# A change to a kernel

A Trainium2 kernel in raw Bass. Each change is traced through the code before it is run; then its result is given, and at the end why.

## The inputs

From the reference program:

~~~python
kernel_name = 'mk_gnn_resnorm_d4_gnn_r64_f7ae83'
~~~

The reference program's inputs, by name, type and shape:

~~~text
x: float32 [100000, 128]
src: int32 [50000]
dst: int32 [50000]
edge_attr_3: float32 [50000, 3]
edge_weight: float32 [50000]
L0_gnn_W: float32 [128, 128]
L0_gnn_att: float32 [1, 4, 64]
L0_gnn_bias: float32 [128]
L1_gnn_Wq: float32 [128, 128]
L1_gnn_Wk: float32 [128, 128]
L1_gnn_Wv: float32 [128, 128]
L1_gnn_Wo: float32 [128, 128]
L2_gnn_W0: float32 [128, 128]
L2_gnn_b0: float32 [128]
L2_gnn_W1: float32 [128, 128]
L2_gnn_b1: float32 [128]
L3_gnn_W_up0: float32 [32, 32]
L3_gnn_W_up1: float32 [32, 32]
L3_gnn_mlp_w0: float32 [8, 64]
L3_gnn_mlp_b0: float32 [64]
L3_gnn_mlp_w1: float32 [64, 64]
L3_gnn_mlp_b1: float32 [64]
L3_gnn_mlp_w2: float32 [64, 128]
L3_gnn_mlp_b2: float32 [128]
L3_gnn_W_out0: float32 [64, 32]
L3_gnn_W_out1: float32 [64, 32]
~~~

## The kernel

This version passes the check below. Parts that the changes do not touch are left out, as marked.

~~~python
from contextlib import ExitStack
import concourse.bass as bass
from concourse import mybir
ALU = mybir.AluOpType
ACT = mybir.ActivationFunctionType
F32 = mybir.dt.float32
I32 = mybir.dt.int32
P = 128
N = 100000
E = 50000
D = 128
HEADS = 4
# ... lines 13 to 21 left out
BUFS = 4
ITEMS = NSUPER
EIGHTS = CHUNKS // 8
PER_BUF = [-(-(ITEMS - u) // BUFS) for u in range(BUFS)]
# ... lines 26 to 53 left out
    def sb(name, shape, dtype=F32):
        return ctx.enter_context(nc.sbuf_tensor(f"{stage}_{name}", shape, dtype))
    def ps(name, shape, dtype=F32):
        return ctx.enter_context(nc.psum_tensor(f"{stage}_{name}", shape, dtype))
# ... lines 58 to 83 left out
def wait_item(engine, sems, t, u, back, by=1):
    if not isinstance(t, int) or BUFS * t + u - back >= 0:
        engine.wait_ge(*of_item(sems, t, u, back, by))
def pipeline(engine, *parts, first=0, last=None):
    parts = [(f, lag, more[0] if more else ITEMS) for f, lag, *more in parts]
    latest = max(lag for _, lag, _ in parts)
    last = max(lag + count for _, lag, count in parts) if last is None else last
    whole = min(lag + count for _, lag, count in parts) - 1
    start = max(2 + -(-latest // BUFS), -(-first // BUFS))
    end = min(last, whole) // BUFS
    def slot(t, u):
        for f, lag, count in parts:
            v = u - lag
            if not isinstance(t, int) or 0 <= BUFS * t + v < count:
                f(t + v // BUFS, v % BUFS)
    if end <= start:
        start = end = last // BUFS
    for q in range(first, min(start * BUFS, last)):
        slot(q // BUFS, q % BUFS)
    if end > start:
        with engine.Fori(start, end) as t:
            for u in range(BUFS):
                slot(t, u)
    for q in range(max(first, end * BUFS), last):
        slot(q // BUFS, q % BUFS)
# ... lines 109 to 131 left out
def goes_on(K, t, u, width=4):
# ... lines 133 to 136 left out
def prepare(nc, A, T, K):
    with ExitStack() as ctx:
        sb, ps, sem, sems, owned = stage_makers(nc, ctx, "prep")
# ... lines 140 to 193 left out
        def _(sp):
# ... lines 195 to 223 left out
            for half in range(2):
                rows_of = slice(64 * half, 64 * half + 64)
                sp.dma_start(K["m1"][rows_of, rows_of], A["L3_gnn_mlp_w1"]).then_inc(small_loaded, 16)
                sp.dma_start(K["m2"][rows_of, half, :], A["L3_gnn_mlp_w2"]).then_inc(small_loaded, 16)
                sp.dma_start(K["mb0"][rows_of, :], A["L3_gnn_mlp_b0"].rearrange("(c a) -> c a", a=1)).then_inc(small_loaded, 16)
                sp.dma_start(K["mb1"][rows_of, :], A["L3_gnn_mlp_b1"].rearrange("(c a) -> c a", a=1)).then_inc(small_loaded, 16)
# ... lines 230 to 237 left out
        def _(act):
# ... lines 239 to 246 left out
            for tile, name in [(K["bias0"], "L0_gnn_bias"), (K["b0"], "L2_gnn_b0"), (K["b1"], "L2_gnn_b1"), (K["mb2"], "L3_gnn_mlp_b2")]:
                act.dma_start(tile[:], A[name].rearrange("(a d) -> a d", a=1).broadcast_to([P, D])).then_inc(w_loaded, 16)
# ... lines 249 to 265 left out
        def _(dve):
# ... lines 267 to 272 left out
            dve.memset(K["m1"][:], 0.0)
            dve.memset(K["m2"][:], 0.0)
# ... lines 275 to 296 left out
            def take(first, last):
                for n in range(first, last):
# ... lines 299 to 364 left out
def scores_and_sort(nc, A, T, K):
    with ExitStack() as ctx:
        sb, ps, sem, sems, owned = stage_makers(nc, ctx, "sort")
# ... lines 368 to 431 left out
        def _(dve):
# ... lines 433 to 605 left out
            def shift_x(t, u):
                dve.wait_ge(x_loaded[u], 16 * t + 16)
                dve.tensor_tensor(x[u][:], x[u][:], shift[:].unsqueeze(1).broadcast_to([P, WIDE, D]), ALU.add).then_inc(x_used[u], 1)
# ... lines 609 to 617 left out
            pipeline(dve, (scale_x, 1, WIDES), (shift_x, 0, WIDES))
        @block.tensor
        def _(pe):
            def turn(t, u):
# ... lines 622 to 628 left out
            def score(t, u):
                pe.wait_ge(copied[u], 2 * t + 2)
                wait_item(pe, al_ready, t, u, 1)
                for j in range(4):
                    pe.matmul(sps[:, j, 0:HEADS], xdT[u % 2][:, j, :], K["wa"][:, HEADS:8], start=True, stop=False)
                    mm = pe.matmul(sps[:, j, 0:HEADS], xsT[u % 2][:, j, :], K["wa"][:, 0:HEADS], start=False, stop=True)
                mm.then_inc(scored[u], 1)
            parts = [(score, 2), (turn, 0)]
            place_now = 0
            for n, halves in enumerate(turns):
                upto = TURN_SLOTS[n]
                if upto > place_now:
                    pipeline(pe, *parts, first=place_now, last=upto)
# ... lines 642 to 647 left out
            pipeline(pe, *parts, first=place_now)
        @block.scalar
        def _(act):
            def copy(t, u):
                act.wait_ge(turned[u], t + 1)
                wait_item(act, scored, t, u, 2)
                act.copy(xdT[u % 2][:], tpd[u % 2][:]).then_inc(copied[u], 1)
                act.copy(xsT[u % 2][:], tps[u % 2][:]).then_inc(copied[u], 1)
            def take(t, u):
                act.wait_ge(scored[u], t + 1)
                wait_item(act, al_stored, t, u, 4, 16)
                act.copy(al[u][:], sps[:, :, 0:HEADS]).then_inc(al_ready[u], 1)
            def root(t, u):
                act.wait_ge(norm["stats_ready"][u], t + 1)
                wait_item(act, ratio, t, u, 4)
                act.activation(norm["sd"][u][:], norm["mv"][u][:, :, 1], ACT.Sqrt, bias=K["quarter_eps2"][:, 0:1],
                               scale=(1.0 + EPS / 4.0) / D).then_inc(norm["root_ready"][u], 1)
                act.activation(sd1[u][:], norm["mv"][u][:, :, 1], ACT.Sqrt, bias=K["eps"][:, 0:1], scale=1.0 / D).then_inc(second_root[u], 1)
            act.wait_ge(o_zeroed, 2)
            pipeline(act, (lambda t, u: norm_apply(norm, act, t, u, o_stored), BEFORE + 1, WIDES), (root, BEFORE, WIDES),
                     (take, 2), (copy, 1))
        @block.sync
        def _(sp):
# ... lines 671 to 691 left out
            pipeline(sp, *parts, first=0, last=SORTED_SLOT)
# ... lines 693 to 695 left out
            pipeline(sp, *parts, first=SORTED_SLOT)
# ... lines 697 to 699 left out
            for u in range(BUFS):
                sp.wait_ge(xd_stored[u], 16 * PER_BUF[u])
                sp.wait_ge(al_stored[u], 16 * PER_BUF[u])
# ... lines 703 to 708 left out
def segment_tiles(sb, name, heads):
# ... lines 710 to 712 left out
    for row in ("first", "end", "full", "link", "neglink", "a", "nega", "arev", "linkn", "b", "c"):
# ... lines 714 to 724 left out
def turn_by_tensor(pe, turner, ident, first=0, last=None):
    for n in range(first, len(turner["turns"]) if last is None else last):
        pe.wait_ge(turner["ready"], n + 1)
        pe.transpose(turner["out"][:], turner["scr"][:], ident[:]).then_inc(turner["done"], 1)
def find_segments(dve, link, turner, seg, ids):
# ... lines 730 to 739 left out
    for col, row in [(ids[:, 0:1], seg["r_first"]), (ids[:, F - 1:F], seg["r_end"]), (seg["fullcol"][:], seg["r_full"])]:
        turn_by_vector(dve, turner, lambda scr: dve.tensor_copy(scr[:, 0:H], col.broadcast_to([P, H])))
# ... lines 742 to 794 left out
def gat_softmax(nc, A, T, K):
    with ExitStack() as ctx:
        sb, ps, sem, sems, owned = stage_makers(nc, ctx, "gsm")
# ... lines 798 to 841 left out
        def _(pool):
# ... lines 843 to 858 left out
            for u in range(BUFS):
                pool.wait_ge(scattered[u], 64 * PER_BUF[u])
        @block.sync
        def _(sp):
# ... lines 863 to 870 left out
            for g in range(8):
                chunks = T["ew"].rearrange("a (t g i) -> a g t i", g=8, i=P)[:, g]
                sp.dma_start(K["emb"][NB * g:NB * (g + 1)].rearrange("p (t i) -> p t i", i=P), chunks.broadcast_to([NB, EIGHTS, P])).then_inc(ew_loaded, 16)
            for g in range(8):
                sp.dma_start(K["m0g"][NB * g:NB * (g + 1), g // 2, 64 * (g % 2):64 * (g % 2) + 64], A["L3_gnn_mlp_w0"]).then_inc(w_loaded, 16)
# ... lines 876 to 892 left out
            pipeline(sp, (load_x, 0, HALVES), (store_z, 3, HALVES), (store_o, 5, HALVES))
# ... lines 894 to 899 left out
        def _(act):
            def copy(t, u):
                act.wait_ge(turned[u], t + 1)
                wait_item(act, z_made, t, u, 2)
                act.copy(xT[u % 2][:], tp[u % 2][:]).then_inc(copied[u], 1)
            def relu(t, u):
                act.wait_ge(z_made[u], t + 1)
                wait_item(act, multiplied, t, u, 4)
                act.activation(zT[u][:].rearrange("p j i -> p (j i)"), zp[u % 2][:], ACT.Relu, bias=K["b0col"][:, 0:1]).then_inc(z_ready[u], 1)
            def copy_z(t, u):
                act.wait_ge(multiplied[u], t + 1)
                wait_item(act, z_stored, t, u, 4, 16)
                act.copy(z[u][:], hp[u % 2][:]).then_inc(z_copied[u], 1)
            def root(t, u):
                act.wait_ge(norm["stats_ready"][u], t + 1)
                wait_item(act, ratio, t, u, 4)
                act.activation(norm["sd"][u][:], norm["mv"][u][:, :, 1], ACT.Sqrt, bias=K["eps2"][:, 0:1],
                               scale=(1.0 + EPS) / D).then_inc(norm["root_ready"][u], 1)
                act.activation(sd1[u][:], norm["mv"][u][:, :, 1], ACT.Sqrt, bias=K["eps"][:, 0:1], scale=1.0 / D).then_inc(second_root[u], 1)
# ... lines 919 to 921 left out
            parts = [(apply, 4, HALVES), (root, 3, HALVES), (copy_z, 2, HALVES), (relu, 1, HALVES), (copy, 0, HALVES)]
            act.wait_ge(o_zeroed, BUFS)
            pipeline(act, *parts, last=SPLIT)
            act.wait_ge(clipped, 1)
            act.activation(flat, flat, ACT.Square, bias=center[0:rows_r, 0:1], scale=float(NB - 1)).then_inc(squared, 1)
# ... lines 927 to 933 left out
            pipeline(act, *parts, first=SPLIT)
        @block.vector
        def _(dve):
# ... lines 937 to 947 left out
            dve.memset(K["m0g"][:], 0.0).then_inc(w_zero, 1)
# ... lines 949 to 959 left out
            def add(t, u):
# ... lines 961 to 964 left out
                dve.tensor_tensor(bp[:], hp[u % 2][:], K["b1"][:].unsqueeze(1).broadcast_to([P, 4, D]), ALU.add).then_inc(biased[u], 1)
# ... lines 966 to 979 left out
            pipeline(dve, *parts, last=SPLIT)
# ... lines 981 to 991 left out
            for u in range(BUFS):
                dve.wait_ge(gathered[u], 64 * PER_BUF[u])
# ... lines 994 to 1013 left out
            pipeline(dve, *parts, first=SPLIT)
        @block.tensor
        def _(pe):
            def turn(t, u):
# ... lines 1018 to 1022 left out
            def first(t, u):
# ... lines 1024 to 1026 left out
            def second(t, u):
                pe.wait_ge(z_ready[u], t + 1)
                wait_item(pe, biased, t, u, 2)
                for j in range(4):
                    mm = pe.matmul(hp[u % 2][:, j, :], zT[u][:, j, :], K["w1"][:], start=True, stop=True)
                mm.then_inc(multiplied[u], 1)
            parts = [(second, 2, HALVES), (first, 1, HALVES), (turn, 0, HALVES)]
            turn_by_tensor(pe, turner, K["ident"], last=EARLY_TURNS)
            pipeline(pe, *parts, last=SPLIT)
            turn_by_tensor(pe, turner, K["ident"], first=EARLY_TURNS)
            pipeline(pe, *parts, first=SPLIT)
    end_stage(nc, owned)
def gat_sums(nc, A, T, K):
    with ExitStack() as ctx:
        sb, ps, sem, sems, owned = stage_makers(nc, ctx, "gsu")
# ... lines 1042 to 1060 left out
        def _(sp):
            full, tail = E // CHUNKS, E % CHUNKS
            first, even = 96, full // 16 * 16
            sp.dma_start(raw[0:first].rearrange("p f h -> p (f h)"),
                         T["alpha"][0:first * CHUNKS, :].rearrange("(p f) h -> p (f h)", f=CHUNKS)).then_inc(loaded, 16)
            sp.wait_ge(raw_zero, 1)
            sp.dma_start(raw[first:even].rearrange("p f h -> p (f h)"),
                         T["alpha"][first * CHUNKS:even * CHUNKS, :].rearrange("(p f) h -> p (f h)", f=CHUNKS)).then_inc(loaded, 16)
# ... lines 1069 to 1125 left out
        def _(act):
            act.activation(warm[:], K["one"][:], ACT.Sqrt)
            act.wait_ge(totals_ready, 1)
            act.activation(roots[:], v[:, HEADS, :], ACT.Sqrt, bias=K["one"][:, 0:1]).then_inc(line_ready, 1)
            for h in range(1, HEADS + 2, 2):
                act.wait_ge(rows_turned, h + 1)
                act.copy(K["totB"][:, h, :].rearrange("p (r b) -> p b r", b=4), turned[1][:, :, 0:quarter]).then_inc(taken_by_act, 1)
            act.wait_ge(rows_taken, HEADS // 2 + 1)
            act.activation(K["dsqrtB"][:], K["totB"][:, HEADS, :], ACT.Sqrt, bias=K["one"][:, 0:1]).then_inc(roots_ready, 1)
# ... lines 1135 to 1145 left out
def norm_of(sb, sems, eps, y, o, width=G, root_degree=None, bufs=BUFS, ps=None):
# ... lines 1147 to 1187 left out
def norm_root(norm, act, t, u, bias=None):
    act.wait_ge(norm["stats_ready"][u], t + 1)
    act.activation(norm["sd"][u][:], norm["var"][u], ACT.Sqrt, bias=(bias or norm["eps"])[:, 0:1], scale=1.0 / D).then_inc(norm["root_ready"][u], 1)
# ... lines 1191 to 1206 left out
def norm_apply(norm, act, t, u, stored, by=16):
    act.wait_ge(norm["scale_ready"][u], t + 1)
    wait_item(act, stored, t, u, norm["bufs"], by)
    for g in range(norm["width"]):
        ac = act.activation(norm["o"][u][:, g, :], norm["y"][u][:, g, :], ACT.Identity,
                            bias=norm["nb"][u][:, g:g + 1], scale=norm["rs"][u][:, g:g + 1])
    ac.then_inc(norm["normed"][u], 1)
def first_layer(nc, A, T, K):
    with ExitStack() as ctx:
        sb, ps, sem, sems, owned = stage_makers(nc, ctx, "l0")
        x = [sb(f"x{u}", [P, G, D]) for u in range(BUFS)]
        xT = [sb(f"xT{v}", [P, G, P]) for v in range(2)]
        y = [sb(f"y{u}", [P, G, D]) for u in range(BUFS)]
        o = [sb(f"o{u}", [P, G, ROW1]) for u in range(BUFS)]
        tp = ps("tp", [P, G, P])
        hp = [ps(f"hp{v}", [P, G, D]) for v in range(2)]
        loaded, turned, copied, multiplied = sems("loaded"), sems("turned"), sems("copied"), sems("multiplied")
        shifted, scaled, summed, stored, o_set = sems("shifted"), sems("scaled"), sems("summed"), sems("stored"), sem("o_set")
        norm = norm_of(sb, sems, K["eps"], y, [tile[:, :, 0:D] for tile in o], width=G, ps=ps)
        block = ctx.enter_context(nc.Block())
        @block.sync
        def _(sp):
            def load(t, u):
                wait_item(sp, summed, t, u, 4)
                sp.dma_start(as_tile_rows(x[u][:]), tile_rows(T["xdst"], t, u, G)).then_inc(loaded[u], 16)
            def store(t, u):
                sp.wait_ge(norm["normed"][u], t + 1)
                sp.dma_start(tile_rows(T["t12"][0:EP], t, u, G), as_tile_rows(o[u][:])).then_inc(stored[u], 16)
            pipeline(sp, (load, 0, EIGHTS), (store, 6, EIGHTS))
            for u in range(BUFS):
                sp.wait_ge(stored[u], 16 * per_buf(EIGHTS)[u])
        @block.gpsimd
        def _(pool):
            def shift(t, u):
                pool.wait_ge(turned[u], t + 1)
                pool.tensor_tensor(x[u][:], x[u][:], K["bias0"][:].unsqueeze(1).broadcast_to([P, G, D]), ALU.add).then_inc(shifted[u], 1)
            def add(t, u):
                pool.wait_ge(shifted[u], t + 1)
                pool.wait_ge(scaled[u], t + 1)
                pool.tensor_tensor(y[u][:], y[u][:], x[u][:], ALU.add).then_inc(summed[u], 1)
            pipeline(pool, (add, 3, EIGHTS), (shift, 1, EIGHTS))
        @block.tensor
        def _(pe):
            def turn(t, u):
                pe.wait_ge(loaded[u], 16 * t + 16)
                wait_item(pe, copied, t, u, 1)
                for j in range(G):
                    tr = pe.transpose(tp[:, j, :], x[u][:, j, :], K["ident"][:])
                tr.then_inc(turned[u], 1)
            def multiply(t, u):
                pe.wait_ge(copied[u], t + 1)
                wait_item(pe, scaled, t, u, 2)
                for j in range(G):
                    mm = pe.matmul(hp[u % 2][:, j, :], xT[u % 2][:, j, :], K["wh"][:], start=True, stop=True)
                mm.then_inc(multiplied[u], 1)
            pipeline(pe, (multiply, 1, EIGHTS), (turn, 0, EIGHTS))
        @block.scalar
        def _(act):
            def copy(t, u):
                act.wait_ge(turned[u], t + 1)
                wait_item(act, multiplied, t, u, 2)
                act.copy(xT[u % 2][:], tp[:]).then_inc(copied[u], 1)
            act.wait_ge(o_set, BUFS)
            pipeline(act, (copy, 0, EIGHTS), (lambda t, u: norm_root(norm, act, t, u), 4, EIGHTS), (lambda t, u: norm_apply(norm, act, t, u, stored), 5, EIGHTS))
        @block.vector
        def _(dve):
            def scale(t, u):
                dve.wait_ge(multiplied[u], t + 1)
                wait_item(dve, norm["normed"], t, u, 4)
                dve.tensor_tensor(y[u][:].rearrange("p j (a c) -> p j a c", a=HEADS),
                                  hp[u % 2][:].rearrange("p j (a c) -> p j a c", a=HEADS),
                                  eight_each(K["totB"], t, u)[:, 0:HEADS].rearrange("p a j -> p j a").unsqueeze(3).broadcast_to([P, G, HEADS, HC]),
                                  ALU.mult).then_inc(scaled[u], 1)
            def measure(t, u):
                dve.wait_ge(summed[u], t + 1)
                norm_measure(norm, dve, t, u)
            for u in range(BUFS):
                dve.memset(o[u][:, :, D:ROW1], 1.0).then_inc(o_set, 1)
            pipeline(dve, (measure, 4, EIGHTS), (scale, 2, EIGHTS), (lambda t, u: norm_scale(norm, dve, t, u), 4, EIGHTS))
    end_stage(nc, owned)
def attention_scores(nc, A, T, K):
    with ExitStack() as ctx:
        sb, ps, sem, sems, owned = stage_makers(nc, ctx, "asc")
        xs = [sb(f"xs{u}", [P, 4, ROW1]) for u in range(BUFS)]
        xd = [sb(f"xd{u}", [P, 4, D]) for u in range(BUFS)]
        xdT = [sb(f"xdT{v}", [P, 4, P]) for v in range(2)]
        prod = [sb(f"prod{u}", [P, 4, D]) for u in range(BUFS)]
# ... lines 1294 to 1306 stand in the diff
        wp_ready, w_ready, w_stored = sems("wp_ready"), sems("w_ready"), sems("w_stored")
        all_scored, scores_turned, rows_ready, rows_stored = sem("all_scored"), sem("scores_turned"), sem("rows_ready"), sem("rows_stored")
        block = ctx.enter_context(nc.Block())
        @block.gpsimd
        def _(pool):
            for q in range(ITEMS):
                t, u = q // BUFS, q % BUFS
                wait_item(pool, kept, t, u, 4)
                wait_item(pool, stored, t, u, 4, 16)
                for j in range(4):
                    c = 4 * q + j
                    pool.indirect_dma_start(xs[u][:, j, :], None, T["t12"][0:EP + N],
                                            bass.IndirectOffsetOnAxis(K["idx_a"][:, c:c + 1], 0)).then_inc(gathered[u], 16)
        @block.sync
        def _(sp):
            def store(t, u):
                sp.wait_ge(gathered[u], 64 * t + 64)
                sp.dma_start(tile_rows(T["xsrc"], t, u), as_tile_rows(xs[u][:])).then_inc(stored[u], 16)
            def load(t, u):
                wait_item(sp, turned, t, u, 4)
                sp.dma_start(xd[u][:], part_rows(T["t12"][0:EP], t, u)).then_inc(loaded[u], 16)
# ... lines 1328 to 1334 stand in the diff
            for u in range(BUFS):
                sp.wait_ge(stored[u], 16 * PER_BUF[u])
                sp.wait_ge(w_stored[u], 16 * PER_BUF[u])
        @block.tensor
        def _(pe):
            def turn(t, u):
                pe.wait_ge(loaded[u], 16 * t + 16)
                wait_item(pe, copied, t, u, 2)
                for j in range(4):
                    tr = pe.transpose(tp[u % 2][:, j, :], xd[u][:, j, :], K["ident"][:])
                tr.then_inc(turned[u], 1)
            def multiply(t, u):
                pe.wait_ge(copied[u], t + 1)
                wait_item(pe, dotted, t, u, 2)
                for j in range(4):
# ... lines 1350 to 1372 stand in the diff
        @block.scalar
        def _(act):
            def copy(t, u):
                act.wait_ge(turned[u], t + 1)
                wait_item(act, multiplied, t, u, 2)
# ... lines 1378 to 1390 stand in the diff
                dve.wait_ge(multiplied[u], t + 1)
                dve.wait_ge(gathered[u], 64 * t + 64)
                for j in range(4):
                    dt = dve.tensor_tensor_reduce(prod[u][:, j, :], qp[u % 2][:, j, :], xs[u][:, j, 0:D], 1.0, 0.0, ALU.mult, ALU.add,
                                                  four_scores[u][:, j:j + 1])
                dt.then_inc(dotted[u], 1)
                dve.wait_ge(dotted[u], t + 1)
                dve.tensor_copy(four(K["kB"], t, u), xs[u][:, :, D])
                dve.tensor_tensor(four(scores, t, u), four_scores[u][:], xs[u][:, :, D], ALU.mult).then_inc(kept[u], 1)
# ... lines 1400 to 1407 stand in the diff
            dve.wait_ge(scores_turned, 1)
            dve.tensor_copy(rows[0:CHUNKS // 4], sT[0:CHUNKS // 4]).then_inc(rows_ready, 1)
    end_stage(nc, owned)
def attention_softmax(nc, A, T, K):
    with ExitStack() as ctx:
        sb, ps, sem, sems, owned = stage_makers(nc, ctx, "asm")
        e = sb("e", [P, CHUNKS])
        run = sb("run", [P, CHUNKS])
        top = sb("top", [P, CHUNKS])
        tot = sb("tot", [P, CHUNKS])
        rows = sb("rows", [P, 4, P])
        wp = ps("wp", [P, 4, P])
        turner = turner_of(sb, ps, sem)
        loaded, chain_v, shifted, ex_ready = sem("loaded"), sem("chain_v"), sem("shifted"), sem("ex_ready")
        w_ready, w_stored, rows_loaded, rows_turned = sem("w_ready"), sem("w_stored"), sem("rows_loaded"), sem("rows_turned")
        cont_loaded = sem("cont_loaded")
        block = ctx.enter_context(nc.Block())
        quarter = CHUNKS // 4
        @block.sync
        def _(sp):
            sp.dma_start(e[:], T["w"].rearrange("(p f) -> p f", f=CHUNKS)).then_inc(loaded, 16)
            sp.wait_ge(w_ready, 1)
            sp.dma_start(T["w"].rearrange("(p f) -> p f", f=CHUNKS), e[:]).then_inc(w_stored, 16)
            sp.wait_ge(w_stored, 16)
            sp.dma_start(rows[0:quarter].rearrange("p b i -> p (b i)"), T["w"].rearrange("(r f) -> r f", f=4 * P)).then_inc(rows_loaded, 16)
            sp.wait_ge(cont_loaded, 16)
        @block.scalar
        def _(act):
            act.wait_ge(loaded, 16)
            act.dma_start(K["cont"][:], T["cont"][0:1, 0:EP].broadcast_to([P, EP])).then_inc(cont_loaded, 16)
            act.wait_ge(shifted, 1)
            act.activation(e[:], e[:], ACT.Exp).then_inc(ex_ready, 1)
        @block.vector
        def _(dve):
            link = chain_of(dve, chain_v)
            link(dve.memset(turner["scr"][:], 0.0))
            link(dve.memset(rows[:], 0.0))
            dve.wait_ge(loaded, 16)
            segment_scan(dve, link, turner, K["seg"], "max", run[:].unsqueeze(1), e[:].unsqueeze(1))
            segment_scan(dve, link, turner, K["seg"], "fill", top[:].unsqueeze(1), run[:].unsqueeze(1))
            dve.tensor_tensor(e[:], e[:], top[:], ALU.subtract).then_inc(shifted, 1)
            dve.wait_ge(ex_ready, 1)
            segment_scan(dve, link, turner, K["seg"], "sum", run[:].unsqueeze(1), e[:].unsqueeze(1))
            segment_scan(dve, link, turner, K["seg"], "fill", tot[:].unsqueeze(1), run[:].unsqueeze(1))
            link(dve.reciprocal(top[:], tot[:]))
            dve.tensor_tensor(e[:], e[:], top[:], ALU.mult).then_inc(w_ready, 1)
            dve.wait_ge(rows_turned, 1)
            link(dve.tensor_copy(K["wB"][:].rearrange("p (r b) -> p b r", b=4), wp[:, :, 0:quarter]))
            link(dve.tensor_tensor(K["wB"][:], K["wB"][:], K["kB"][:], ALU.mult))
        @block.tensor
        def _(pe):
            turn_by_tensor(pe, turner, K["ident"])
            pe.wait_ge(rows_loaded, 16)
            for b in range(4):
                tr = pe.transpose(wp[:, b, :], rows[:, b, :], K["ident"][:])
            tr.then_inc(rows_turned, 1)
    end_stage(nc, owned)
def second_layer(nc, A, T, K):
    with ExitStack() as ctx:
        sb, ps, sem, sems, owned = stage_makers(nc, ctx, "ats")
        xs = [sb(f"xs{u}", [P, G, ROW1]) for u in range(BUFS)]
        xw = [sb(f"xw{u}", [P, G, D]) for u in range(BUFS)]
        own = [sb(f"own{u}", [P, G, ROW1]) for u in range(BUFS)]
        sc = [sb(f"sc{u}", [P, G * P]) for u in range(BUFS)]
        y = [sb(f"y{u}", [P, G, D]) for u in range(BUFS)]
        o = [sb(f"o{v}", [P, G, ROW1]) for v in range(2)]
        tp = [ps(f"tp{v}", [P, G, P]) for v in range(2)]
        hp = ps("hp", [P, G, D])
        xs_loaded, own_loaded, weighted = sems("xs_loaded"), sems("own_loaded"), sems("weighted")
        turned, scanned, multiplied, summed = sems("turned"), sems("scanned"), sems("multiplied"), sems("summed")
        stored, o_set, zero_set = sems("stored"), sem("o_set"), sem("zero_set")
        applied, taken = sems("applied"), sems("taken")
        norm = norm_of(sb, sems, K["quarter_eps"], y, [tile[:, :, 0:D] for tile in o] * 2, width=G, bufs=2, ps=ps)
        block = ctx.enter_context(nc.Block())
        @block.sync
        def _(sp):
            def load_xs(t, u):
                wait_item(sp, weighted, t, u, 4)
                sp.dma_start(as_tile_rows(xs[u][:]), tile_rows(T["xsrc"], t, u, G)).then_inc(xs_loaded[u], 16)
            def load_own(t, u):
                wait_item(sp, summed, t, u, 4)
                sp.dma_start(as_tile_rows(own[u][:]), tile_rows(T["t12"][0:EP], t, u, G)).then_inc(own_loaded[u], 16)
            def store(t, u):
                sp.wait_ge(applied[u], t + 1)
                sp.dma_start(tile_rows(T["t12"][T12_Z:T12_Z + EP], t, u, G), as_tile_rows(o[u % 2][:])).then_inc(stored[u], 16)
            pipeline(sp, (load_xs, 0, EIGHTS), (load_own, 3, EIGHTS), (store, 8, EIGHTS))
# ... lines 1494 to 1496 left out
        def _(pool):
            def weight(t, u):
                pool.wait_ge(xs_loaded[u], 16 * t + 16)
                wait_item(pool, turned, t, u, 4)
                pool.tensor_tensor(xw[u][:], xs[u][:, :, 0:D], eight(K["wB"], t, u).unsqueeze(2).broadcast_to([P, G, D]), ALU.mult).then_inc(weighted[u], 1)
# ... lines 1502 to 1505 left out
            pipeline(pool, (add, 4, EIGHTS), (weight, 0, EIGHTS))
        @block.tensor
        def _(pe):
            def turn(t, u):
# ... lines 1510 to 1514 left out
            def multiply(t, u):
                pe.wait_ge(scanned[u], t + 1)
                wait_item(pe, taken, t, u, 1)
                for j in range(G):
                    mm = pe.matmul(hp[:, j, :], sc[u][:, j * P:(j + 1) * P], K["wvo"][:], start=True, stop=True)
                mm.then_inc(multiplied[u], 1)
            pipeline(pe, (multiply, 3, EIGHTS), (turn, 1, EIGHTS))
        @block.scalar
        def _(act):
            def apply(t, u):
                act.wait_ge(norm["scale_ready"][u], t + 1)
                wait_item(act, stored, t, u, 2, 16)
                for j in range(G):
                    ac = act.activation(o[u % 2][:, j, 0:D], y[u][:, j, :], ACT.Identity, bias=norm["nb"][u][:, j:j + 1], scale=norm["rs"][u][:, j:j + 1])
                ac.then_inc(applied[u], 1)
            def take(t, u):
                act.wait_ge(multiplied[u], t + 1)
                wait_item(act, applied, t, u, 4)
                act.copy(y[u][:], hp[:]).then_inc(taken[u], 1)
            act.wait_ge(o_set, 2)
            pipeline(act, (take, 4, EIGHTS), (lambda t, u: norm_root(norm, act, t, u), 5, EIGHTS), (apply, 6, EIGHTS))
        @block.vector
        def _(dve):
# ... lines 1538 to 1554 left out
            pipeline(dve, (measure, 5, EIGHTS), (scan, 2, EIGHTS), (scale, 5, EIGHTS))
    end_stage(nc, owned)
def gcn_first(nc, A, T, K):
    with ExitStack() as ctx:
        sb, ps, sem, sems, owned = stage_makers(nc, ctx, "gs0")
# ... lines 1560 to 1584 left out
        def _(sp):
            def load(t, u):
# ... lines 1587 to 1589 left out
            def load_line(t, u):
                wait_item(sp, taken, t, u, 4)
                roots = T["droot"][bass.ds(4 * BUFS * t + 4 * u, 4), :].rearrange("(a c) p -> a (c p)", a=1)
                sp.dma_start(line[u][:], roots.broadcast_to([P, 4 * P])).then_inc(line_loaded[u], 16)
            def store(t, u):
                sp.wait_ge(ready[u], t + 1)
                sp.dma_start(tile_rows(T["z1"][0:EP], t, u), as_tile_rows(o[u][:])).then_inc(stored[u], 16)
            pipeline(sp, (load, 0), (load_line, 1), (store, 9))
            for u in range(BUFS):
                sp.wait_ge(stored[u], 16 * PER_BUF[u])
        @block.tensor
        def _(pe):
            def turn(t, u):
# ... lines 1603 to 1612 left out
            def multiply(t, u):
                pe.wait_ge(z_ready[u], t + 1)
                wait_item(pe, ready, t, u, 2)
                for j in range(4):
                    mm = pe.matmul(hp[u % 2][:, j, :], zT[u][:, j * P:(j + 1) * P], K["w1"][:], start=True, stop=True)
                mm.then_inc(multiplied[u], 1)
            pipeline(pe, (multiply, 5), (lift, 2), (turn, 0))
        @block.scalar
        def _(act):
# ... lines 1622 to 1631 left out
            pipeline(act, (scale, 6), (activate, 4))
        @block.vector
        def _(dve):
# ... lines 1635 to 1649 left out
            pipeline(dve, (scan, 1), (take, 3))
    end_stage(nc, owned)
def gcn_second(nc, A, T, K):
    with ExitStack() as ctx:
        sb, ps, sem, sems, owned = stage_makers(nc, ctx, "gs1")
# ... lines 1655 to 1681 left out
        def _(sp):
# ... lines 1683 to 1694 left out
            def store(t, u):
                sp.wait_ge(norm["normed"][u], t + 1)
                sp.dma_start(tile_rows(T["x3"][0:EP], t, u), as_tile_rows(o[u][:])).then_inc(stored[u], 16)
            pipeline(sp, (load_own, 0), (load_root, 1), (load_x, 3), (store, 9))
            for u in range(BUFS):
                sp.wait_ge(stored[u], 16 * PER_BUF[u])
        @block.tensor
        def _(pe):
            def turn(t, u):
# ... lines 1704 to 1709 left out
            def multiply(t, u):
# ... lines 1711 to 1714 left out
                for j in range(4):
                    mm = pe.matmul(hp[u % 2][:, j, :], lhsT=sc[u][:, j * P:(j + 1) * P], rhs=K["ident"][:], start=False, stop=(j == 3), is_transpose=True)
                mm.then_inc(multiplied[u], 1)
            pe.wait_ge(blocks_set, 64)
            pipeline(pe, (multiply, 2), (turn, 0))
        @block.scalar
        def _(act):
# ... lines 1722 to 1728 left out
            pipeline(act, (lambda t, u: norm_root(norm, act, t, u, bias=K["zero"]), 5), (lift, 3), (lambda t, u: norm_apply(norm, act, t, u, stored), 6))
        @block.vector
        def _(dve):
# ... lines 1732 to 1750 left out
            pipeline(dve, (scan, 1), (add, 4), (lambda t, u: norm_scale(norm, dve, t, u), 5))
    end_stage(nc, owned)
def final_edges(nc, A, T, K):
    parts = 2
    with ExitStack() as ctx:
        sb, ps, sem, sems, owned = stage_makers(nc, ctx, "mss")
# ... lines 1757 to 1780 left out
        def _(sp):
            def load(t, u):
# ... lines 1783 to 1787 left out
            pipeline(sp, (load, 0), (load_y, 7))
        @block.gpsimd
        def _(pool):
# ... lines 1791 to 1806 left out
            for u in range(BUFS):
                pool.wait_ge(scattered[u], 64 * PER_BUF[u])
        @block.tensor
        def _(pe):
# ... lines 1811 to 1816 left out
            def project(t, u):
                pe.wait_ge(x_copied[u], t + 1)
                wait_item(pe, msg_ready, t, u, 2)
                for j in range(4):
                    mm = pe.matmul(up[u % 2][:, j, :], xsT[u % 2][:, j, :], K["wup"][:], start=True, stop=True)
                mm.then_inc(up_ready[u], 1)
# ... lines 1823 to 1829 left out
            def reduce(t, u):
                pe.wait_ge(msg_copied[u], t + 1)
                wait_item(pe, scanned, t, u, 1)
                for a in range(parts):
                    mm = pe.matmul(rp[:], K["wout"][:, a, :], mT[u % 2][:, a, :], start=(a == 0), stop=(a == parts - 1))
                mm.then_inc(reduced_t[u], 1)
# ... lines 1836 to 1841 left out
            pipeline(pe, (turn_x, 1), (turn_back, 9), (project, 3), (reduce, 7), (turn_sums, 5))
        @block.scalar
        def _(act):
# ... lines 1845 to 1850 left out
            def copy_x(t, u):
                act.wait_ge(x_turned[u], t + 1)
                wait_item(act, up_ready, t, u, 2)
                act.copy(xsT[u % 2][:], xtp[:]).then_inc(x_copied[u], 1)
            def copy_msg(t, u):
                act.wait_ge(sums_turned[u], t + 1)
                wait_item(act, reduced_t, t, u, 2)
                for a in range(parts):
                    ac = act.copy(mT[u % 2][:, a, :], tp[:, a].rearrange("p j i -> p (j i)"))
                ac.then_inc(msg_copied[u], 1)
            pipeline(act, (copy_x, 2), (copy_msg, 6), (lambda t, u: norm_root(norm, act, t, u), 11), (scale_x, 0),
                     (lambda t, u: norm_apply(norm, act, t, u, scattered, 64), 12))
        @block.vector
        def _(dve):
            def messages(t, u):
# ... lines 1866 to 1874 left out
                axes = K["rhatB"][:, :, bass.ds(4 * BUFS * t + 4 * u, 4)].rearrange("p c j -> p j c").unsqueeze(3).broadcast_to([P, 4, 3, MUL])
                dve.tensor_tensor(m[:, :, 0], w[:, :, 0], v[:, :, 0], ALU.mult)
                link(dve.tensor_tensor(scaled[:], w[:, :, 1], v[:, :, 0], ALU.mult))
                dve.tensor_tensor(m[:, :, 2:5], scaled[:].unsqueeze(2).broadcast_to([P, 4, 3, MUL]), axes, ALU.mult)
                dve.tensor_tensor(m[:, :, 5:8], w[:, :, 2].unsqueeze(2).broadcast_to([P, 4, 3, MUL]), v[:, :, 1:4], ALU.mult)
# ... lines 1880 to 1898 left out
            pipeline(dve, (scan, 8), (messages, 4), (combine, 10), (lambda t, u: norm_scale(norm, dve, t, u), 11))
    end_stage(nc, owned)
def radial_block(K, t, u):
    return K["emb"][:, bass.ds(t * (BUFS // 2 * P) + u // 2 * P, P)]
# ... lines 1903 to 1922 left out
def kept(sb):
    K = {}
# ... lines 1925 to 1930 left out
    K["bias0"], K["b0"], K["b1"], K["mb2"] = [sb(n, for_weights) for n in ("bias0", "b0", "b1", "mb2")]
    K["m1"], K["m2"] = sb("m1", for_weights), sb("m2", [P, 2, D])
    for n in ("mb0", "mb1", "eps", "one", "zero", "quarter_eps2", "quarter_eps", "eps2", "b0col"):
        K[n] = sb(n, [P, 1])
    for n in ("dstB", "lastB", "ids", "dinvB", "dinv2B", "dsqrtB", "dlastB", "dlast2B", "degepsB", "wB", "kB"):
        K[n] = sb(n, [P, CHUNKS])
    K["rhatB"] = sb("rhatB", [P, 3, CHUNKS])
    for n in ("src_idx", "dst_idx", "scat_idx", "idx_a", "idx_b"):
        K[n] = sb(n, [P, CHUNKS], I32)
# ... lines 1940 to 1942 left out
def build(nc, A, out, stop=99, shown=()):
# ... lines 1944 to 1946 left out
    with ExitStack() as ctx:
        sb = stage_makers(nc, ctx, "kept")[0]
        K = kept(sb)
        radial = ExitStack()
        for stage in STAGES[:stop]:
            if stage is gat_softmax:
                sb_radial = stage_makers(nc, radial, "kept")[0]
                K["m0g"] = sb_radial("m0g", [P, 4, P])
# ... lines 1955 to 1981 left out
~~~

## The check

Each version is built for the chip and then run in the instruction-level simulator with its race detector on. The run must end, and the outputs must be finite and agree with the reference within bounds. A version can fail by a data race, a semaphore race, a deadlock, NaN or inf, wrong values, a read of memory that it has not written, or a refusal by the build. The simulator fills memory that was never written with NaN and refuses most reads of bytes that still belong to an earlier tile. The race detector takes semaphore waits and drains, with what follows from them, as order. Queue order serves between TensorE's matmuls and transposes, except in the row-tile case below; on another engine it does not order a compute instruction's write after an earlier compute instruction's read, whatever the distance. It also counts as data races, when nothing orders them, two engines on one PSUM bank and 32-partition quadrant, reads included; two matmuls from different row tiles of one tiling mode into one bank and quadrant; and two Pool instructions in which different Q7 cores both read or both write the same 16 partitions, the cores being counted from each operand's start partition. A wait on an engine's compute instruction covers its earlier compute instructions. Most reads of SBUF or PSUM bytes last written under another tensor's name are refused, padding included.

## Change 1, to the kernel above

~~~diff
--- before.py
+++ after.py
@@ -1294,13 +1294,14 @@
         four_scores = [sb(f"fs{u}", [P, 4]) for u in range(BUFS)]
         scores = sb("scores", [P, CHUNKS])
         rows = sb("rows", [P, 4, P])
-        h1 = [sb(f"h1{v}", [P, 2, P]) for v in range(2)]
-        h2 = [sb(f"h2{v}", [P, 2, P]) for v in range(2)]
+        h1 = [sb(f"h1{u}", [P, 2, P]) for u in range(BUFS)]
+        h2 = [sb(f"h2{u}", [P, 2, P]) for u in range(BUFS)]
         w = [sb(f"w{u}", [P, 4, D]) for u in range(BUFS)]
         tp = [ps(f"tp{v}", [P, 4, P]) for v in range(2)]
         qp = [ps(f"qp{v}", [P, 4, D]) for v in range(2)]
-        hp1, hp2, wp = ps("hp1", [P, 4, P]), ps("hp2", [P, 4, P]), ps("wp", [P, 4, D])
-        sT = ps("sT", [P, 4, P])
+        hp1, hp2 = ps("hp1", [P, 2, 2, P]), ps("hp2", [P, 2, 2, P])
+        wp = [ps(f"wp{v}", [P, 4, D]) for v in range(2)]
+        sT = wp[0]
         loaded, gathered, turned, copied = sems("loaded"), sems("gathered"), sems("turned"), sems("copied")
         multiplied, dotted, kept, stored = sems("multiplied"), sems("dotted"), sems("kept"), sems("stored")
         h1_ready, h1_done, h2_ready, h2_done = sems("h1_ready"), sems("h1_done"), sems("h2_ready"), sems("h2_done")
@@ -1328,7 +1329,7 @@
             def store_w(t, u):
                 sp.wait_ge(w_ready[u], t + 1)
                 sp.dma_start(tile_rows(T["radial"], t, u), as_tile_rows(w[u][:])).then_inc(w_stored[u], 16)
-            pipeline(sp, (load, 0), (store_w, 4), (store, 3))
+            pipeline(sp, (load, 0), (store_w, 6), (store, 3))
             sp.wait_ge(rows_ready, 1)
             sp.dma_start(T["w"].rearrange("(r f) -> r f", f=4 * P), rows[0:CHUNKS // 4].rearrange("p b i -> p (b i)")).then_inc(rows_stored, 16)
             sp.wait_ge(rows_stored, 16)
@@ -1350,23 +1351,25 @@
                     mm = pe.matmul(qp[u % 2][:, j, :], xdT[u % 2][:, j, :], K["wqk"][:], start=True, stop=True)
                 mm.then_inc(multiplied[u], 1)
             def first(t, u):
-                wait_item(pe, h1_done, t, u, 1)
+                wait_item(pe, h1_done, t, u, 2)
                 for pair in range(2):
-                    mm = pe.matmul(hp1[:, pair, :], K["m0g"][:, 2 * (u % 2) + pair, :], radial_block(K, t, u), start=True, stop=True)
+                    mm = pe.matmul(hp1[:, u % 2, pair, :], K["m0g"][:, 2 * (u % 2) + pair, :], radial_block(K, t, u), start=True, stop=True)
                 mm.then_inc(h1_ready[u], 1)
             def second(t, u):
                 pe.wait_ge(h1_done[u], t + 1)
-                wait_item(pe, h2_done, t, u, 1)
-                pe.matmul(hp2[:, 0:2, :].rearrange("p j i -> p (j i)"), K["m1"][:], h1[u % 2][:].rearrange("p j i -> p (j i)"),
+                wait_item(pe, h2_done, t, u, 2)
+                pe.matmul(hp2[:, u % 2].rearrange("p j i -> p (j i)"), K["m1"][:], h1[u][:].rearrange("p j i -> p (j i)"),
                           start=True, stop=True).then_inc(h2_ready[u], 1)
             def third(t, u):
                 pe.wait_ge(h2_done[u], t + 1)
-                wait_item(pe, w_ready, t, u, 1)
+                wait_item(pe, w_ready, t, u, 2)
                 for pair in range(2):
-                    mm = pe.matmul(wp[:, 2 * pair:2 * pair + 2, :], h2[u % 2][:, pair, :], K["m2"][:], start=True, stop=True)
+                    mm = pe.matmul(wp[u % 2][:, 2 * pair:2 * pair + 2, :], h2[u][:, pair, :], K["m2"][:], start=True, stop=True)
                 mm.then_inc(wp_ready[u], 1)
-            pipeline(pe, (third, 2), (second, 1), (multiply, 2), (first, 0), (turn, 0))
+            pipeline(pe, (third, 4), (second, 2), (multiply, 2), (first, 0), (turn, 0))
             pe.wait_ge(all_scored, 1)
+            for v in range(BUFS):
+                pe.wait_ge(w_ready[v], PER_BUF[v])
             for b in range(4):
                 tr = pe.transpose(sT[0:CHUNKS // 4, b, :], scores[:].rearrange("p (r b) -> p b r", b=4)[:, b, :], K["ident"][:])
             tr.then_inc(scores_turned, 1)
@@ -1378,13 +1381,13 @@
                 act.copy(xdT[u % 2][:], tp[u % 2][:]).then_inc(copied[u], 1)
             def first(t, u):
                 act.wait_ge(h1_ready[u], t + 1)
-                wait_item(act, h2_ready, t, u, 2)
-                act.activation(h1[u % 2][:], hp1[:, 0:2, :], ACT.Silu, bias=K["mb0"][:, 0:1]).then_inc(h1_done[u], 1)
+                wait_item(act, h2_ready, t, u, 4)
+                act.activation(h1[u][:], hp1[:, u % 2], ACT.Silu, bias=K["mb0"][:, 0:1]).then_inc(h1_done[u], 1)
             def second(t, u):
                 act.wait_ge(h2_ready[u], t + 1)
-                wait_item(act, wp_ready, t, u, 2)
-                act.activation(h2[u % 2][:], hp2[:, 0:2, :], ACT.Silu, bias=K["mb1"][:, 0:1]).then_inc(h2_done[u], 1)
-            pipeline(act, (second, 1), (first, 0), (copy, 1))
+                wait_item(act, wp_ready, t, u, 4)
+                act.activation(h2[u][:], hp2[:, u % 2], ACT.Silu, bias=K["mb1"][:, 0:1]).then_inc(h2_done[u], 1)
+            pipeline(act, (second, 2), (copy, 0), (first, 0))
         @block.vector
         def _(dve):
             def dot(t, u):
@@ -1400,8 +1403,8 @@
             def keep(t, u):
                 dve.wait_ge(wp_ready[u], t + 1)
                 wait_item(dve, w_stored, t, u, 4, 16)
-                dve.tensor_tensor(w[u][:], wp[:], K["mb2"][:].unsqueeze(1).broadcast_to([P, 4, D]), ALU.add).then_inc(w_ready[u], 1)
-            pipeline(dve, (keep, 2), (dot, 2))
+                dve.tensor_tensor(w[u][:], wp[u % 2][:], K["mb2"][:].unsqueeze(1).broadcast_to([P, 4, D]), ALU.add).then_inc(w_ready[u], 1)
+            pipeline(dve, (keep, 4), (dot, 2))
             for u in range(BUFS):
                 dve.wait_ge(kept[u], PER_BUF[u])
             dve.sem_inc(all_scored, 1)
~~~

### Trace

Step 1. The diff, hunk by hunk.
- Tiles: `h1` and `h2` go from 2 to `BUFS` = 4 copies of `[P, 2, P]`. `hp1` and `hp2` become `[P, 2, 2, P]`. `wp` becomes a list of two `[P, 4, D]` tiles, and `sT` becomes another name for `wp[0]`.
- Sync queue: `store_w` goes from lag 4 to lag 6.
- Tensor queue: `first`, `second` and `third` wait with `back` 2 instead of 1 on `h1_done`, `h2_done` and `w_ready`. Their outputs are indexed by `u % 2`, and `h1`/`h2` by `u`. `third` moves to lag 4 and `second` to lag 2. Four waits on `w_ready` come before the final transposes.
- Scalar queue: `first` and `second` wait with `back` 4. `second` moves to lag 2, and `copy` moves from lag 1 to lag 0, ahead of `first`.
- Vector queue: `keep` reads `wp[u % 2]` and moves to lag 4.

Step 2. Space. `P` and `D` are 128. Each of `tp0`, `tp1`, `qp0`, `qp1`, `hp1`, `hp2`, `wp0`, `wp1` holds 512 fp32 = 2048 bytes per partition, which is one bank. That makes 8 banks, and the Trainium skill's PSUM page gives 8 per partition. The old list was also 2+2+1+1+1+1 = 8. In SBUF, `h1` and `h2` add four tiles of 1 KiB per partition, so growth is 4 KiB; the total cannot be formed from the printed lines.

Step 3. Operands. `first` writes `hp1[:, u % 2, pair, :]`, 128 columns. `second` writes `hp2[:, u % 2]` as 256 columns, matching the 256 columns of `h1[u]`. `third` writes 256 columns of `wp[u % 2]`. Each stays inside one bank. Each `start=True` matmul stands alone, so clearing written bits across the bank loses no partial sum. The scalar reads have shape `[P, 2, P]`, equal to `h1[u]` and `h2[u]`. All legal.

Step 4. SBUF reuse of `h1` and `h2`. Scalar `first` for item 4 writes `h1[0]`, last read by tensor `second` of item 0. `wait_item(act, h2_ready, t, u, 4)` waits for that item's increment. Scalar `second` for item 4 writes `h2[0]`, read by `third` of item 0, and `wait_item(act, wp_ready, t, u, 4)` covers it. These lines close the reuse on the SBUF side.

Step 5. The `hp1` bank. Before the change, `first` for item q waited on `h1_done` of item q-1, so the tensor engine never wrote the bank while the scalar engine read it. Now the two halves are used alternately, but both lie in the same 2 KiB bank: half 0 is bytes 0 to 1023, half 1 is bytes 1024 to 2047. The question is whether anything else keeps the write of item q away from the read of item q-1.

First trips on the tensor queue, `pipeline(pe, (third, 4), (second, 2), (multiply, 2), (first, 0), (turn, 0))`:
- Slot 0: `first(0)` writes half 0 and increments `h1_ready[0]`; then `turn(0)`.
- Slot 1: `first(1)`. Its `wait_item` has 1 - 2 < 0, so no wait is issued. It writes half 1. Then `turn(1)`.

On the scalar queue, slot 0 runs `copy(0)` and then `first(0)`, which waits `h1_ready[0]` >= 1 and reads half 0. `copy(0)` waits on `turned[0]`, incremented by `turn(0)`, which precedes the tensor engine's `first(1)`. Nothing makes the scalar read wait for `first(1)` to finish, and nothing makes `first(1)` wait for `h1_done[0]`. `turn(1)` waits only on `loaded[1]`, and comes after `first(1)` in any case. The two accesses to one bank are unordered.

Step 6. A middle trip, slot q = 40. Tensor waits before `first(40)`:
- `third(36)`: `h2_done` of 36, `w_ready` of 34.
- `second(38)`: `h1_done` of 38, `h2_done` of 36.
- `multiply(38)`: `copied` of 38, `dotted` of 36.
- `first(40)`: `h1_done` of 38.

The latest scalar instruction covered is `first(38)`. Scalar `copy(39)` and `first(39)` come later on that queue, and no wait names them. In the other direction, scalar `first(39)` waits on `h1_ready` of 39 and `h2_ready` of 35, and `copy(39)` before it on `turned` of 39 and `multiplied` of 37. All of these are met before `first(40)` completes. So the write of `hp1[:, 0]` for item 40 and the read of `hp1[:, 1]` for item 39 are unordered, over all 128 partitions and so all four quadrants. Disjoint columns do not help: the Trainium skill's PSUM page says a different address in the same bank and quadrant still collides, and the check counts two engines on one bank and quadrant as a data race.

Step 7. The `hp2` bank has the same shape. At slot 40, tensor `second(38)` writes half 0. Its waits give `h1_done` of 38 and `h2_done` of 36. Scalar `first(38)` is at scalar slot 38, whose `second` is `second(36)`. Scalar `second(37)`, which reads half 1, is at scalar slot 39 and not covered. It waits on `h2_ready` of 37, already incremented, and not on 38. This is a second unordered pair.

Step 8. The `wp` tiles. `third(q)` writes `wp[u % 2]` and `keep(q-1)` reads the other tile, in another bank. `keep(q-2)` is closed by `wait_item(pe, w_ready, t, u, 2)`. The final transposes into `sT` = `wp[0]` follow `pe.wait_ge(w_ready[v], PER_BUF[v])` for all four buffers, so every `keep` has read. The copy to `rows` waits on `scores_turned`. This place is sound.

Step 9. Could a deadlock come earlier? Tensor slot s needs scalar work up to slot s-2, since `h1_done` and `copied` of s-2 come from there. It needs vector work up to slot s-2 (`w_ready` of s-6, `dotted` of s-4). Scalar slot s-2 needs tensor slot s-2 at most: `h2_ready` of s-4, `turned` and `h1_ready` of s-2. Vector slot s-2 needs `wp_ready` of s-6 and `multiplied` of s-4, both tensor slot s-2. `keep(s-6)` needs `w_stored` of s-10, sync slot s-4. Sync `store_w(s-6)` at slot s needs vector slot s-2. Every edge points backwards, so no cycle forms. Each semaphore still has one incrementing engine or queue, with waits at the same counts per buffer.

Step 10. Weighing. Legality, bank count and progress raise no fault in the printed lines. The unordered pair on the `hp1` bank exists from items 0 and 1 onwards, and `hp2` repeats it two slots later. Splitting one bank into two halves while relaxing the wait to two items gives tensor writes and scalar reads on one bank and quadrant with no order. The forecast is a data race reported as a PSUM bank conflict, on `hp1` first.

Verdict before the run: it fails with a data race (chance of passing: 4 in 100).

### Result

The version failed with a data race.

~~~text
PsumBankConflict: PSUM bank conflict (core 0): Activation READ(asc_hp1) and the earlier PE WRITE(asc_hp1) both use PSUM bank 4, partitions 0-31, and nothing orders them: the earlier instruction is PE instruction #4311 and engine Activation is only synchronized with PE instructions through #4309.
Prior Instruction I-14798 :  PE Matmult out=[dt.float32@asc_hp1_set+384:[[512, 128], [1, 128]]] in=[dt.float32@kept_emb_set:[[6272, 128], [1, 128]], dt.float32@kept_m0g_set+384:[[512, 128], [1, 128]]] start_tensor_calc=True stop_tensor_calc=True tile_size=(128, 128) tile_position=(0, 0)  update:S[asc_h1_ready1]++1
Current Instruction I-15217 : ACT Activation wait:S[asc_h1_ready0]>=1 out=[dt.float32@asc_h10_set:[[256, 128], [1, 256]]] in=[dt.float32@asc_hp1_set:[[512, 128], [1, 256]], dt.float32@kept_mb0_set:[[1, 128], [1, 1]], 1, 0] func=ActivationFunctionType.Silu  update:S[asc_h1_done0]++1
~~~

## Trying a fix

Steps 5 to 7 found it: PE #4311 is item 1's second matmul into `asc_hp1`; Activation, reading item 0, is ordered only through #4309, the end of `turn(0)`. A repair must separate neighbouring items by bank, for `hp2` too, with all eight banks already taken.

~~~diff
--- before.py
+++ after.py
@@ -1300,5 +1300,5 @@
         tp = [ps(f"tp{v}", [P, 4, P]) for v in range(2)]
         qp = [ps(f"qp{v}", [P, 4, D]) for v in range(2)]
-        hp1, hp2 = ps("hp1", [P, 2, 2, P]), ps("hp2", [P, 2, 2, P])
+        hp = [ps(f"hp{v}", [P, 2, 2, P]) for v in range(2)]
         wp = [ps(f"wp{v}", [P, 4, D]) for v in range(2)]
         sT = wp[0]
@@ -1354,10 +1354,10 @@
                 wait_item(pe, h1_done, t, u, 2)
                 for pair in range(2):
-                    mm = pe.matmul(hp1[:, u % 2, pair, :], K["m0g"][:, 2 * (u % 2) + pair, :], radial_block(K, t, u), start=True, stop=True)
+                    mm = pe.matmul(hp[u % 2][:, 0, pair, :], K["m0g"][:, 2 * (u % 2) + pair, :], radial_block(K, t, u), start=True, stop=True)
                 mm.then_inc(h1_ready[u], 1)
             def second(t, u):
                 pe.wait_ge(h1_done[u], t + 1)
                 wait_item(pe, h2_done, t, u, 2)
-                pe.matmul(hp2[:, u % 2].rearrange("p j i -> p (j i)"), K["m1"][:], h1[u][:].rearrange("p j i -> p (j i)"),
+                pe.matmul(hp[u % 2][:, 1].rearrange("p j i -> p (j i)"), K["m1"][:], h1[u][:].rearrange("p j i -> p (j i)"),
                           start=True, stop=True).then_inc(h2_ready[u], 1)
             def third(t, u):
@@ -1367,5 +1367,5 @@
                     mm = pe.matmul(wp[u % 2][:, 2 * pair:2 * pair + 2, :], h2[u][:, pair, :], K["m2"][:], start=True, stop=True)
                 mm.then_inc(wp_ready[u], 1)
-            pipeline(pe, (third, 4), (second, 2), (multiply, 2), (first, 0), (turn, 0))
+            pipeline(pe, (third, 4), (first, 0), (second, 2), (multiply, 2), (turn, 0))
             pe.wait_ge(all_scored, 1)
             for v in range(BUFS):
@@ -1383,9 +1383,9 @@
                 act.wait_ge(h1_ready[u], t + 1)
                 wait_item(act, h2_ready, t, u, 4)
-                act.activation(h1[u][:], hp1[:, u % 2], ACT.Silu, bias=K["mb0"][:, 0:1]).then_inc(h1_done[u], 1)
+                act.activation(h1[u][:], hp[u % 2][:, 0], ACT.Silu, bias=K["mb0"][:, 0:1]).then_inc(h1_done[u], 1)
             def second(t, u):
                 act.wait_ge(h2_ready[u], t + 1)
                 wait_item(act, wp_ready, t, u, 4)
-                act.activation(h2[u][:], hp2[:, u % 2], ACT.Silu, bias=K["mb1"][:, 0:1]).then_inc(h2_done[u], 1)
+                act.activation(h2[u][:], hp[u % 2][:, 1], ACT.Silu, bias=K["mb1"][:, 0:1]).then_inc(h2_done[u], 1)
             pipeline(act, (second, 2), (copy, 0), (first, 0))
         @block.vector
~~~

In slot s only bank s % 2 is used: `first(s)`, then `second(s-2)`. The scalar `second(s-2)` waits on `h2_ready`, covering both writes, and its `first(s)` follows. Two slots later, `h1_done` of s covers both reads before the bank is written again; in the tail `h2_done` does. The new risk is sharing a bank between layers, which rests on the new tensor order. The count stays eight banks, and no wait turns circular. A pass is likely. Chance of passing: 90 in 100.

The patched version passed the check.

The pass bears out the cause and cures the fault; the patched version was not run on a chip. No run tested bank regrouping and reordering apart. "In the tail `h2_done` does" is false: `h2_done` of s-4 leaves out `first(s-2)`; `second(s-2)`'s wait on `h1_done` of s-2 covers both reads. Given up: scalar `second(s-2)` overlapping tensor `first(s)`. With the earlier tensor order, that scalar `second` could await `h1_ready` of s instead, wherever item s exists; this was not run. "A repair must separate neighbouring items by bank" is too strong: `back` 1 on `h1_done` and `h2_done` would also order the pairs, but would take back the two-item distance.

## Why change 1 failed

The rule is the PSUM skill page's: two engines collide by bank and quadrant, so disjoint columns do not help. Before the change, `wait_item` with `back` 1 on `h1_done` and `h2_done` put each write after the previous item's read.

A chip would be harmed where the accesses overlap: the page measures `PSUM_COLLISION` and wrong reads for this engine pair, disjoint columns included. Not run on a chip.

The trace in hindsight. Step 5 decided it: its first trip names the exact pair in the message. Step 6's slot 40 recounts correctly.

Step 9 is false in "Every edge points backwards": scalar slot s-2 needs tensor slot s-2, an edge of zero slots. Vector slot s-2 needs tensor slot s-2 in the same way, and the step leaves out `turn(s)`, which waits on `loaded` of s from sync slot s. No cycle forms, because the tensor queue's needs from the scalar and vector queues go back two slots, and `load(s)` itself waits on `turned` of s-4, four slots back, behind sync stores that wait on `w_ready` of s-7 and `gathered` of s-4. The step also leaves out `gathered`: `dot(s-4)` waits on the Pool queue's item s-4, which waits on `kept` and `stored` of s-8, so this path leads back too. The patched version keeps these lags and the `back` 2 waits, and its pass shows that they can finish with its tensor order; the failing version's progress is not run to the end.

Step 7's second fault, on `hp2`, follows from the code but was not reported. The patched version lacks it, since neighbouring items use different banks. Its pass also supports step 8 on `wp` and `sT`, whose lines it leaves alone.

To carry over. When a change double-buffers a PSUM tile by halves and loosens its wait, check whether both halves lie in one 2 KiB bank and share a 32-partition quadrant; if so, the write of one half and the other engine's read of the other must still be ordered by waits, or the halves must be moved to different banks or quadrants.
